# A change to a kernel

A Trainium2 kernel in raw Bass. Each change is traced through the code before it is run; then its result is given, and at the end why.

## The inputs

From the reference program:

~~~python
kernel_name = 'mk_flamingo_gated_d4_seqx_r8_f17b95'
~~~

The reference program's inputs, by name, type and shape:

~~~text
x: float32 [16, 64, 128]
ctx_1024: float32 [16, 64, 128]
mask_BxS_ff1: float32 [16, 64]
mask_BxS2_ik0: int32 [16, 64]
g_xattn: float32 [4]
g_ffn: float32 [4]
L0_ffn_gate_w: float32 [8, 128]
L0_ffn_gate_b: float32 [8]
L0_ffn_w1: float32 [8, 128, 512]
L0_ffn_b1: float32 [8, 512]
L0_ffn_w2: float32 [8, 512, 128]
L0_ffn_b2: float32 [8, 128]
L1_xattn_wq: float32 [128, 128]
L1_xattn_bq: float32 [128]
L1_xattn_wk: float32 [128, 128]
L1_xattn_bk: float32 [128]
L1_xattn_wv: float32 [128, 128]
L1_xattn_bv: float32 [128]
L1_xattn_wo: float32 [128, 128]
L1_xattn_bo: float32 [128]
L1_ffn_Wg: float32 [8, 128]
L1_ffn_W1: float32 [8, 352, 128]
L1_ffn_W2: float32 [8, 128, 352]
L1_ffn_W3: float32 [8, 352, 128]
L2_xattn_Ws: float32 [128, 128]
L2_xattn_W: float32 [128, 128]
L2_xattn_w: float32 [128, 1]
L2_xattn_b: float32 [1, 128]
L2_xattn_Wcw: float32 [1, 128]
L2_xattn_bcw: float32 [1]
L2_xattn_Wcb: float32 [1, 128]
L2_xattn_bcb: float32 [1]
L2_ffn_Wg: float32 [16, 128]
L2_ffn_W1: float32 [16, 128, 128]
L2_ffn_b1: float32 [16, 128]
L2_ffn_W2: float32 [16, 128, 128]
L2_ffn_b2: float32 [16, 128]
L2_ffn_W3: float32 [16, 128, 128]
L2_ffn_b3: float32 [16, 128]
L3_xattn_W_q: float32 [128, 128]
L3_xattn_W_k: float32 [128, 128]
L3_xattn_W_v: float32 [128, 128]
L3_xattn_W_o: float32 [128, 128]
L3_ffn_shared_up: float32 [1, 128, 512]
L3_ffn_shared_down: float32 [1, 512, 128]
L3_ffn_routed_up: float32 [8, 128, 512]
L3_ffn_routed_down: float32 [8, 512, 128]
L3_ffn_router_w: float32 [128, 8]
~~~

## The kernel

This version passes the check below. Parts that the changes do not touch are left out, as marked.

~~~python
from contextlib import ExitStack
import numpy as np
import concourse.bass as bass
from concourse import mybir
F32 = mybir.dt.float32
F32R = mybir.dt.float32r
BF16 = mybir.dt.bfloat16
I32 = mybir.dt.int32
ACT = mybir.ActivationFunctionType
ALU = mybir.AluOpType
AX = mybir.AxisListType.X
P = 128
B, S = 16, 64
T = B * S
TILES = T // P
HALF = T // 2
HT = TILES // 2
HEADS, HD = 16, 8
PAIRS = B // 2
EPS = 1e-5
DECAY = 0.9
NEG = -1e30
# ... lines 23 to 40 left out
    def run(self, eng, body):
        body(0)
        if self.loop_end > 1:
            with eng.Fori(1, self.loop_end) as it:
                body(it)
        for it in range(max(self.loop_end, 1), self.bodies):
            body(it)
MOES = [
    Moe(0, 8, 512, False, 2, 2, biases=5),
    Moe(1, 8, 352, True, 2, 2),
    Moe(2, 16, 128, True, 4, 4, biases=3),
    Moe(3, 9, 512, False, 2, 2, routed=8),
]
PACKS = {
    "p_first": {"gates": (8,), "ident": (P,), "cen": (P,)},
    "p_attn1": {"rope": (4, S), "hmask": (4,), "rmask": (4,), "abias": (7,), "attn1": (6, P), "wg0": (8,), "gb0": (8,)},
    "p_rest": {"attn3": (6, P), "wg1": (8,), "wg2": (16,), "before": (4, 4), "wg3": (8,), "l2w": (2, P), "l2pad": (63,), "l2uv": (2, 158), "l2b": (3,),
               "perm": (P,)},
    "p_bf16": {"ident16": (P,), "sel8": (8, P), "sel16": (16, P)},
}
def bcast(ap, dim, count):
    shape = list(ap.shape)
    return ap.unsqueeze(dim).broadcast_to(shape[:dim] + [count] + shape[dim:])
def flamingo(nc, a, out):
    ctx = ExitStack()
    with ctx:
        def sb(name, shape, dt=F32):
            return ctx.enter_context(nc.sbuf_tensor(name, shape, dt))
        def sem(name):
            return ctx.enter_context(nc.semaphore(name))
# ... lines 71 to 73 left out
        n_lo = sb("n_lo", [P, T], F32R)
        xc = sb("xc", [P, T])
        sq = sb("sq", [P, T])
        diag = sb("diag", [P, T])
        ctxT = sb("ctxT", [P, T])
        kT = [sb("kT1", [P, T]), sb("kT3", [P, T])]
        vblk = [sb("vblk1", [P, B, 8, 18]), sb("vblk3", [P, B, 8, 18])]
        txt = sb("txt", [P, T])
        uv = sb("uv", [P, 2, S])
        work = sb("work", [P, 12 * T])
        wslot = max(m.width * m.unroll for m in MOES)
        w_f32 = sb("w_f32", [P, wslot])
# ... lines 86 to 105 left out
        rope, hmask, rmask, perm = packed["rope"], packed["hmask"], packed["rmask"], packed["perm"]
        wqk1, wqk3, abias, l2w = packed["attn1"], packed["attn3"], packed["abias"], packed["l2w"]
        l2pad, l2uvpad, l2b = packed["l2pad"], packed["l2uv"], packed["l2b"]
        ident16, sel = packed["ident16"], {8: packed["sel8"], 16: packed["sel16"]}
        wg, gb0 = [packed[f"wg{m.layer}"] for m in MOES], packed["gb0"]
# ... lines 111 to 113 left out
        minus_half = sb("minus_half", [P, TILES])
        qmask = sb("qmask", [P, S], I32)
        mbias = sb("mbias", [P, 2, S])
        var_eps = sb("var_eps", [P, TILES])
        rstd = sb("rstd", [P, TILES])
        rt = {k: sb(f"rt_{k}", [P, TILES * 16]) for k in ("lg", "cur", "e", "top8", "above", "equal", "rank", "chosen", "w")}
        rt_m = sb("rt_m", [P, 4, 4 * TILES])
        gsp = sb("gsp", [P, TILES, 3 * 16], BF16)
        gT = sb("gT", [P, T], BF16)
        mx = sb("mx", [P, 2, HEADS])
        rsum = sb("rsum", [P, 2, HEADS])
        ao = sb("ao", [P, 2, P])
        st2 = sb("st2", [P, 6, 8])
        ps = ctx.enter_context(nc.psum_tensor("ps", [P, 8, 512], F32))
        kexp = work[:, 0:4 * T].rearrange("p (b h k) -> p b h k", b=B, h=4)
        q_rows = work[:, 4 * T:8 * T].rearrange("p (r t) -> p r t", r=4)
        s_sub = work[:, 8 * T:10 * T].rearrange("p (r c) -> p r c", r=2)
        p_exp, p_tr = y_g, g_sb
        qT, aoT = xc, sq
        SCB = (2, 0)
        DOTS = (6, 5)
        KBANK = ((6, 6), (0, 2))
        VBANK = (6, 0)
        sums = work[:, 0:6 * T].rearrange("p (r c) -> p r c", r=3)
        tanhs = work[:, 6 * T:12 * T].rearrange("p (r c) -> p r c", r=3)
        in_x, in_ctx = sem("in_x"), sem("in_ctx")
        in_pack = {name: sem(f"in_{name}") for name in (*PACKS, "mask")}
        consts = sem("consts")
        tg_ready, zeros = sem("tg_ready"), sem("zeros")
        dve_link, pool_link = sem("dve_link"), sem("pool_link")
        x_done = [sem("x_done0"), sem("x_done1")]
        ln = {k: sem(f"ln_{k}") for k in ("mean", "xc", "sq", "var", "eps", "rstd", "diag", "bc", "n", "hi", "lo")}
        pre = {k: sem(f"pre_{k}") for k in ("kv", "scan", "proj", "k", "v", "vcp", "txt", "txtcp", "uv", "uvcp", "wo")}
        at = {k: sem(f"at_{k}") for k in ("q", "qT", "q_rows_lo", "q_rows_hi", "kexp", "sc", "max", "sub", "exp", "tr", "trcp", "pv", "ao", "aot", "aocp", "proj")}
        x2 = {k: sem(f"x2_{k}") for k in ("feat", "fb", "sumA", "sumB", "tanh", "dot", "soft", "exp", "wb", "tw", "d", "bc")}
        once = {k: sem(f"rt_{k}") for k in ("logit", "cur", "e", "w", "gsp", "gtr", "gT")}
        mo = [{k: sem(f"m{m.layer}_{k}") for k in ["g_full", "gcp", "hid", "act", "hi", "h_ready", "h_used", "gate", "acc", "whu", "whd", "wlu", "wld"]
              + ["mul"] * m.gated + ["xn"] * (m.layer == 3)} for m in MOES]
        w_in = [[sem(f"w{m.layer}_in{u}") for u in range(m.unroll)] for m in MOES]
        s_out = sem("s_out")
        def route_view(name, width):
            return rt[name][:, 0:TILES * width].rearrange("p (c e) -> p c e", e=width)
        def linker(eng, s):
            count = [0]
            def link(ins):
                count[0] += 1
                ins.then_inc(s, 1)
                eng.wait_ge(s, count[0])
            return link
        def half(t):
            return slice(t * HALF, (t + 1) * HALF)
        def gate_parts(m, eng, link):
            E = m.routed
            w = route_view("w", E)
            part = [gsp[:, :, r * E:(r + 1) * E] for r in range(3)]
            eng.wait_ge(once["w"], m.layer + 1)
            link(eng.tensor_copy(part[0], w))
            link(eng.tensor_tensor(w, w, part[0], ALU.subtract))
            link(eng.tensor_copy(part[1], w))
            link(eng.tensor_tensor(w, w, part[1], ALU.subtract))
            eng.tensor_copy(part[2], w).then_inc(once["gsp"], 1)
        POOL_SUMS = [g for g in range(2 * B) if (g % 3 == 2 if g < 12 else g % 2 == 1)]
        def sum_of(g):
            b, f = g // 2, (g // 2) * S + 32 * (g % 2)
            return (sums[:, g % 3].rearrange("p (f s) -> p f s", s=S), bcast(xc[:, f:f + 32], 2, S), bcast(txt[:, b * S:(b + 1) * S], 1, 32))
        block = ctx.enter_context(nc.Block())
        @block.sync
        def _(sp):
            sp.dma_start(x[:, :], a["xT"]).then_inc(in_x, 16)
            sp.dma_start(packed["p_first"][:, :], a["p_first"]).then_inc(in_pack["p_first"], 16)
            sp.dma_start(ctxT[:, :], a["ctxT"]).then_inc(in_ctx, 16)
            sp.dma_start(packed["p_attn1"][:, :], a["p_attn1"]).then_inc(in_pack["p_attn1"], 16)
            sp.dma_start(packed["p_rest"][:, :], a["p_rest"]).then_inc(in_pack["p_rest"], 16)
            def load(m, u, e):
                dst = w_f32[:, u * m.width:(u + 1) * m.width]
                src = a[f"w{m.layer}"][bass.ds(e, 1)].rearrange("e p w -> (e p) w")
                sp.dma_start(dst, src).then_inc(w_in[m.layer][u], 16)
            for m in MOES:
                if m.layer:
                    sp.wait_ge(mo[m.layer - 1]["wld"], MOES[m.layer - 1].experts)
                for u in range(m.unroll):
                    load(m, u, u)
                if m.layer == 0:
                    sp.dma_start(packed["p_bf16"][:, :].bitcast(mybir.dt.uint16), a["p_bf16"]).then_inc(in_pack["p_bf16"], 16)
                    sp.dma_start(qmask[:, :], a["mask_rows"]).then_inc(in_pack["mask"], 16)
                def body(it):
                    for u in range(m.unroll):
                        if not isinstance(it, int) or (it + 1) * m.unroll + u < m.experts:
                            sp.wait_ge(mo[m.layer]["wld"], it * m.unroll + u + 1)
                            load(m, u, (it + 1) * m.unroll + u)
                m.run(sp, body)
            for t in range(2):
                sp.wait_ge(x_done[t], 8)
                sp.dma_start(out[:, half(t)], x[:, half(t)]).then_inc(s_out, 16)
            sp.wait_ge(s_out, 32)
        @block.tensor
        def _(pe):
            def keep_busy(count, bank):
                for _ in range(count):
                    pe.matmul(ps[:, bank], ident16, sel[8].rearrange("p e c -> p (e c)")[:, 0:HALF], start=True, stop=True)
            def norm_mean(j, t):
                if j:
                    pe.wait_ge(x_done[t], j)
                pe.matmul(ps[:, t], cen_w, x[:, half(t)], start=True, stop=True).then_inc(ln["mean"], 1)
            def norm_var(j, t):
                pe.wait_ge(ln["sq"], 2 * j + t + 1)
                for i in range(HT):
                    c = t * HT + i
                    mm = pe.matmul(ps[:, 2 + t, i:i + 1], sq[:, c * P:(c + 1) * P], var_w[:, :], start=True, stop=True)
                mm.then_inc(ln["var"], 1)
            def norm_spread(j, t):
                pe.wait_ge(ln["diag"], 2 * j + t + 1)
                pe.matmul(ps[:, 4 + t], ones_w[:, :], diag[:, half(t)], start=True, stop=True).then_inc(ln["bc"], 1)
            def logits(m, t):
                E = m.routed
                pe.wait_ge(ln["n"], 2 * (2 * m.layer + 1) + t + 1)
                for c in range(t * HT, (t + 1) * HT):
                    mm = pe.matmul(ps[:, 6, c * E:(c + 1) * E], n[:, c * P:(c + 1) * P], wg[m.layer], start=True, stop=True)
                mm.then_inc(once["logit"], 1)
            def norm(j, between=None):
# ... lines 234 to 243 left out
                for t in range(2):
                    norm_spread(j, t)
                pe.wait_ge(ln["xc"], 2 * j + 2)
            def norm_rest(j):
                keep_busy(2, 3)
                norm_mean(j, 1)
                keep_busy(3, 3)
                if j != 5:
                    norm_spread(j, 0)
                norm_var(j, 1)
                logits(MOES[j // 2], 0)
                keep_busy(4, 7)
                norm_spread(j, 1)
                pe.wait_ge(ln["xc"], 2 * j + 2)
            def prepare_keys(i, t):
                w, bank = (wqk1, wqk3)[i], KBANK[i][t]
                pe.matmul(ps[:, bank], w[:, 2], ctxT[:, half(t)], start=True, stop=True)
                pe.matmul(ps[:, bank + 1], w[:, 3], ctxT[:, half(t)], start=True, stop=True).then_inc(pre["proj"], 1)
            def prepare_values(i, q, part=None):
                w, r = (wqk1, wqk3)[i], 4 * i + q
                if q >= 2 and not part:
                    pe.wait_ge(pre["vcp"], r - 1)
                for b in range(4 * q + 2 * (part or 0), 4 * q + (2 if part == 0 else 4)):
                    for h2 in range(2):
                        mm = pe.matmul(ps[h2 * S:(h2 + 1) * S, VBANK[i] + q % 2, (b % 4) * P:(b % 4 + 1) * P],
                                       ctxT[:, b * S:(b + 1) * S], w[:, 4], start=True, stop=True)
                if part != 0:
                    mm.then_inc(pre["v"], 1)
            def prepare_text():
                for t in range(2):
                    pe.matmul(ps[:, 6 + t], l2w[:, 0], ctxT[:, half(t)], start=True, stop=True).then_inc(pre["txt"], 1)
            def prepare_weighted(r, part):
                for b in range(B // 2 * part, B // 2 * (part + 1)):
                    mm = pe.matmul(ps[:, 7, r * S:(r + 1) * S], l2uvpad[:, r, 30 - 2 * b:30 - 2 * b + P], ctxT[:, b * S:(b + 1) * S],
                                   start=(b == 0), stop=(b == B - 1))
                if part:
                    mm.then_inc(pre["uv"], 1)
            def attention(i):
                w = (wqk1, wqk3)[i]
                for t in range(2):
                    pe.wait_ge(ln["n"], 2 * (2, 6)[i] + t + 1)
                    if t == 1:
                        pe.wait_ge(ln["n"], 2 * (2, 6)[i] + 2)
                    pe.matmul(ps[:, 4 * t], w[:, 0], n[:, half(t)], start=True, stop=True)
                    pe.matmul(ps[:, 4 * t + 1], w[:, 1], n[:, half(t)], start=True, stop=True).then_inc(at["q"], 1)
                if i == 0:
                    prepare_values(0, 2)
                    prepare_values(0, 3)
                base = PAIRS * i
                def scores(p):
# ... lines 294 to 299 left out
                    for r in range(4):
                        cols = slice(256 * (r % 2), 256 * (r % 2) + 256)
                        for b in range(2):
                            c = p * P + b * S
                            mm = pe.matmul(ps[b * S:(b + 1) * S, SCB[p % 2] + r // 2, cols], q_rows[:, r, c:c + S],
                                           kexp[:, 2 * p + b], start=True, stop=True)
                    mm.then_inc(at["sc"], 1)
                def turn(p):
                    g = base + p
                    pe.wait_ge(at["exp"], g + 1)
                    if p == 0:
                        pe.wait_ge(at["qT"], 2 * i + 2)
                    for hp in range(8):
                        if hp % 4 == 0 and g:
                            pe.wait_ge(at["trcp"], 2 * g - 1 + hp // 4)
                        mm = pe.transpose(ps[:, 4 + hp // 4, (hp % 4) * P:(hp % 4 + 1) * P],
                                          p_exp[:, p % 2, hp * P:(hp + 1) * P], ident)
                        if hp % 4 == 3:
                            mm.then_inc(at["tr"], 1)
                def values(p):
                    g = base + p
                    if g:
                        pe.wait_ge(at["ao"], g)
                    for hp in range(8):
                        if hp % 4 == 0:
                            pe.wait_ge(at["trcp"], 2 * g + 1 + hp // 4)
                        for b in range(2):
                            mm = pe.matmul(ps[b * S:(b + 1) * S, 6, hp * 18:(hp + 1) * 18],
                                           p_tr[:, p % 2, hp * P + b * S:hp * P + (b + 1) * S],
                                           vblk[i][:, 2 * p + b, hp], start=True, stop=True)
                    mm.then_inc(at["pv"], 1)
                def turn_out(p):
                    g = base + p
                    pe.wait_ge(at["ao"], g + 1)
                    if g:
                        pe.wait_ge(at["aocp"], g)
                    if p == HT:
                        pe.wait_ge(x_done[0], (3, 7)[i])
                    pe.transpose(ps[:, 7, 0:P], ao[:, p % 2], ident).then_inc(at["aot"], 1)
                def project(t):
                    pe.wait_ge(at["aocp"], base + HT * (t + 1))
                    pe.wait_ge(pre["wo"], i + 1)
                    pe.matmul(ps[:, 7], w[:, 5], aoT[:, half(t)], start=True, stop=True).then_inc(at["proj"], 1)
                scores(0)
                scores(1)
                for p in range(PAIRS):
                    turn(p)
                    if p + 2 < PAIRS:
                        scores(p + 2)
                    if p == PAIRS - 1:
                        norm_mean((3, 7)[i], 0)
                    if p == HT + 2:
                        turn_out(HT)
                    values(p)
                    if p == HT + 1:
                        project(0)
                    elif p:
                        turn_out(p - 1)
                norm_var((3, 7)[i], 0)
                turn_out(PAIRS - 1)
                project(1)
            def weights_out(t, r):
                pe.wait_ge(x2["d"], 2 * t + r + 1)
                pe.matmul(ps[:, (0, 6)[t] + r], ones_w[:, :], (diag, sq)[r][:, half(t)], start=True, stop=True).then_inc(x2["bc"], 1)
            def pair_sums():
                pe.wait_ge(pre["txtcp"], 2)
                for t in range(2):
                    pe.wait_ge(ln["n"], 2 * 4 + t + 1)
                    pe.matmul(ps[:, t], l2w[:, 1], n[:, half(t)], start=True, stop=True).then_inc(x2["feat"], 1)
                for g in range(2 * B):
                    if g in (4, 5):
                        prepare_keys(1, g - 4)
                    if 8 <= g < 16:
                        if g == 8:
                            pe.wait_ge(pre["k"], 4)
                        prepare_values(1, (g - 8) // 2, g % 2)
                    if 16 <= g < 20:
                        prepare_weighted((g - 16) // 2, g % 2)
                    if g == 29:
                        pe.wait_ge(pre["vcp"], 8)
                    if g in (29, 30):
                        weights_out(0, g - 29)
                    pe.wait_ge(x2["tanh"], g + 1)
                    for q in range(4):
                        mm = pe.matmul(ps[32 * q:32 * q + 32, DOTS[g // B]], l2pad[:, 31 - g:63 - g],
                                       tanhs[:, g % 3, q * 512:(q + 1) * 512], start=(g % B == 0), stop=(g % B == B - 1))
                    mm.then_inc(x2["dot"], 1)
                norm_mean(5, 0)
                norm_var(5, 0)
                keep_busy(8, 3)
                norm_spread(5, 0)
                keep_busy(4, 3)
                for r in range(2):
                    weights_out(1, r)
            def moe(m):
                s, L = mo[m.layer], m.layer
                j, N, U, E = 2 * L + 1, m.n, m.unroll, m.routed
                def wap(w, u, lo, size, rows=P):
                    return w[0:rows, u * m.width + lo:u * m.width + lo + size]
                def products(dst, u, lo, size, rows, hi, low, first=True, last=True):
                    passes = [(w_hi, hi), (w_hi, low), (w_lo, hi)]
                    for c, (wt, mv) in enumerate(passes):
                        for i in range(len(dst)):
                            mm = pe.matmul(dst[i], wap(wt, u, lo, size, rows), mv[i],
                                           start=(first and c == 0), stop=(last and c == 2))
                    return mm
                def up(it, k):
                    u, sl, step = (k // N) % U, k % 2, it * m.steps + k
# ... lines 408 to 438 left out
                def spread(it, k):
                    e = it * U + k // N
                    if isinstance(it, int) and e == 0:
                        pe.wait_ge(once["gT"], m.layer + 1)
                    else:
                        pe.wait_ge(s["gcp"], e)
                    for t in range(2):
                        mm = pe.matmul(ps[:, 6 + t], sel[E][:, bass.ds(e, 1)].rearrange("p a c -> p (a c)"), gT[:, half(t)], start=True, stop=True)
                    mm.then_inc(s["g_full"], 1)
                if L == 0:
# ... lines 449 to 457 left out
                def turn_gates():
                    if L == 0:
                        pe.wait_ge(in_pack["p_bf16"], 16)
                    pe.wait_ge(once["gsp"], L + 1)
                    for c in range(TILES):
                        mm = pe.transpose(ps[0:3 * E, 7].bitcast(BF16)[:, c * P:(c + 1) * P], gsp[:, c, 0:3 * E], ident16)
                    mm.then_inc(once["gtr"], 1)
# ... lines 465 to 488 left out
            def second_keys():
                pe.wait_ge(pre["k"], 1)
                prepare_keys(0, 1)
# ... lines 492 to 507 left out
        def _(act):
            def norm_square(j, t):
                act.wait_ge(ln["mean"], 2 * j + t + 1)
                act.activation(sq[:, half(t)], ps[:, t], ACT.Square).then_inc(ln["sq"], 1)
            def norm_copy(j, t):
                act.copy(xc[:, half(t)], ps[:, t]).then_inc(ln["xc"], 1)
            def norm_high(j, t):
                act.wait_ge(ln["n"], 2 * j + t + 1)
                act.copy(n_hi[:, half(t)], n[:, half(t)]).then_inc(ln["hi"], 1)
            def norm(j):
                for t in range(2):
                    norm_square(j, t)
                for t in range(2):
                    norm_copy(j, t)
                if j % 2:
                    for t in range(2):
                        norm_high(j, t)
            def norm_rest(j):
                norm_square(j, 1)
                norm_copy(j, 1)
                for t in range(2):
                    norm_high(j, t)
            def split_hi(m, it, k):
# ... lines 531 to 535 left out
                o = u * m.width
                act.copy(w_hi[:, o:o + m.up], w_f32[:, o:o + m.up]).then_inc(s["whu"], 1)
                if m.biases:
                    act.copy(w_hi[:, o + m.up:o + m.split], w_f32[:, o + m.up:o + m.split])
                    if not (isinstance(it, int) and e < U):
                        act.wait_ge(s["gate"], m.gates * (e - U + 1))
                    act.copy(w_bias[:, u, 0:m.biases], w_f32[:, o + m.split:o + m.width]).then_inc(s["whd"], 1)
                else:
                    act.copy(w_hi[:, o + m.up:o + m.split], w_f32[:, o + m.up:o + m.split]).then_inc(s["whd"], 1)
            def first_weights(m):
                if m.layer:
                    act.wait_ge(mo[m.layer - 1]["h_used"], MOES[m.layer - 1].down_total)
                for u in range(m.unroll):
                    split_hi(m, 0, u)
            def prepare_text():
                for t in range(2):
                    act.wait_ge(pre["txt"], t + 1)
                    act.copy(txt[:, half(t)], ps[:, 6 + t]).then_inc(pre["txtcp"], 1)
            def attention(i):
                base = PAIRS * i
                def out_copy(p):
                    act.wait_ge(at["aot"], base + p + 1)
                    if i == 0:
                        ins = act.activation(aoT[:, p * P:(p + 1) * P], ps[:, 7, 0:P], ACT.Identity, bias=abias[:, 6:7])
                    else:
                        ins = act.copy(aoT[:, p * P:(p + 1) * P], ps[:, 7, 0:P])
                    ins.then_inc(at["aocp"], 1)
                for t in range(2):
# ... lines 564 to 567 left out
                for p in range(PAIRS):
# ... lines 569 to 571 left out
                    act.activation(p_exp[:, p % 2], s_sub[:, p % 2], ACT.Exp).then_inc(at["exp"], 1)
                    if p >= 2:
                        out_copy(p - 2)
                    for hh in range(2):
                        act.wait_ge(at["tr"], 2 * (base + p) + hh + 1)
                        if base + p >= 2:
                            act.wait_ge(at["pv"], base + p - 1)
                        act.copy(p_tr[:, p % 2, half(hh)], ps[:, 4 + hh]).then_inc(at["trcp"], 1)
                    if p == PAIRS - 1:
                        norm_square((3, 7)[i], 0)
                out_copy(PAIRS - 2)
                norm_copy((3, 7)[i], 0)
                out_copy(PAIRS - 1)
            def softmax_exp(t):
                act.wait_ge(x2["soft"], t + 1)
                act.activation(h_act[:, 0, 0:512], h_act[:, 1, 0:512], ACT.Exp).then_inc(x2["exp"], 1)
            def weights_tanh(t):
                act.wait_ge(x2["wb"], t + 1)
                for r in range(2):
                    act.activation(st2[:, 4 + r], st2[:, 2 + r], ACT.Tanh, bias=l2b[:, 1 + r:2 + r]).then_inc(x2["tw"], 1)
            def pair_sums():
                for g in range(2 * B):
                    if g == 20:
                        softmax_exp(0)
                    if g == 26:
                        weights_tanh(0)
                    of_pool = len([p for p in POOL_SUMS if p <= g])
                    if g in POOL_SUMS:
                        act.wait_ge(x2["sumB"], of_pool)
                    else:
                        act.wait_ge(x2["sumA"], g + 1 - of_pool)
                    if g >= 3:
                        act.wait_ge(x2["dot"], g - 2)
                    act.activation(tanhs[:, g % 3], sums[:, g % 3], ACT.Tanh).then_inc(x2["tanh"], 1)
                norm_square(5, 0)
                norm_copy(5, 0)
                softmax_exp(1)
                weights_tanh(1)
            def moe(m):
                s, L = mo[m.layer], m.layer
                N, U, E = m.n, m.unroll, m.routed
                if L == 2:
                    act.wait_ge(once["logit"], 2 * (m.layer + 1))
                    act.activation(route_view("e", E), ps[:, 6, 0:TILES * E].rearrange("p (c e) -> p c e", e=E), ACT.Sigmoid).then_inc(once["e"], 1)
                else:
                    act.wait_ge(once["cur"], (1, 2, 0, 3)[m.layer])
                    act.activation(route_view("e", E), route_view("cur", E), ACT.Exp).then_inc(once["e"], 1)
                def hidden(it, k):
                    step, sl = it * m.steps + k, k % 2
                    act.wait_ge(s["hid"], step + 1)
                    if m.biases and k % N == 0:
                        act.wait_ge(s["whd"], it * U + k // N + 1)
                    if not (isinstance(it, int) and step < 2):
                        act.wait_ge(s["h_ready"], step - 1)
                    if m.gated:
                        size = m.chunks[(k % N) // 2][1]
                        kw = {"bias": w_bias[:, (k // N) % U, 0:1]} if L == 2 else {}
                        act.activation(h_act[0:size, sl, 0:HALF], ps[0:size, 2 * sl], ACT.Silu, **kw).then_inc(s["act"], 1)
                    else:
                        kw = {"bias": w_bias[:, (k // N) % U, k % N:k % N + 1]} if L == 0 else {}
                        act.activation(h_act[:, sl], ps[:, 2 * sl:2 * sl + 2].rearrange("p a c -> p (a c)"), ACT.Gelu, **kw).then_inc(s["act"], 1)
                def high(it, k):
                    step, sl, size = it * m.steps + k, k % 2, m.chunks[(k % N) // 2][1]
                    act.wait_ge(s["mul"], step + 1)
                    if not (isinstance(it, int) and step < 2):
                        act.wait_ge(s["h_used"], step - 1)
                    act.copy(h_hi[0:size, sl, 0:HALF], h_act[0:size, sl, 0:HALF]).then_inc(s["hi"], 1)
                def gates(it, k):
                    e = it * U + k
                    act.wait_ge(s["g_full"], e + 1)
                    if not (isinstance(it, int) and e < 2):
                        act.wait_ge(s["gate"], m.gates * (e - 1))
                    act.copy(g_sb[:, k % 2], ps[:, 6:8].rearrange("p a c -> p (a c)")).then_inc(s["gcp"], 1)
                def copy_gates():
                    act.wait_ge(once["gtr"], L + 1)
                    act.wait_ge(zeros, 1)
                    act.copy(gT[0:3 * E, :], ps[0:3 * E, 7].bitcast(BF16)).then_inc(once["gT"], 1)
                lag = 4 if m.act_high else 3
                def after(it, k):
                    if isinstance(it, int) and it == 0 and k == N and L != 2:
                        copy_gates()
                    e = (k - 1) // N if (k - 1) % N == N - 1 else None
                    if e is not None and not (isinstance(it, int) and not 0 <= it * U + e < E):
                        gates(it, e)
                    e = (k - lag) // N if (k - lag) % N == N - 1 else None
                    if e is not None and not (isinstance(it, int) and not U <= it * U + e + U < m.experts):
                        split_hi(m, it, e + U)
                def body(it):
                    for k in range(m.steps):
                        if isinstance(it, int) and it == 0 and k == 2 and L == 2:
                            copy_gates()
                        if not isinstance(it, int) or it * m.steps + k < m.total:
                            hidden(it, k)
                            if m.act_high and not (isinstance(it, int) and it == 0 and k == 0):
                                high(it, k - 1)
                        after(it, k)
# ... lines 668 to 673 left out
            act.wait_ge(in_pack["p_first"], 16)
            act.activation(tg, tg, ACT.Tanh).then_inc(tg_ready, 1)
            act.wait_ge(in_ctx, 16)
            act.activation(diag[:, :], ctxT[:, :], ACT.Square).then_inc(pre["kv"], 1)
# ... lines 678 to 698 left out
        def _(dve):
            link = linker(dve, dve_link)
            def norm_eps(j, t):
                dve.wait_ge(ln["var"], 2 * j + t + 1)
                dve.tensor_scalar(var_eps[:, t * HT:(t + 1) * HT], ps[:, 2 + t, 0:HT], EPS, None, ALU.add).then_inc(ln["eps"], 1)
            def norm_diag(j, t):
                dve.wait_ge(ln["rstd"], 2 * j + t + 1)
                dve.tensor_tensor(diag[:, half(t)].rearrange("p (c k) -> p c k", k=P), bcast(ident, 1, HT),
                                  bcast(rstd[:, t * HT:(t + 1) * HT], 2, P), ALU.mult).then_inc(ln["diag"], 1)
            def norm_out(j, t):
                dve.wait_ge(ln["bc"], 2 * j + t + 1)
                dve.wait_ge(ln["xc"], 2 * j + t + 1)
                dve.tensor_tensor(n[:, half(t)], xc[:, half(t)], ps[:, 4 + t], ALU.mult).then_inc(ln["n"], 1)
            def norm_low(j, t):
                dve.wait_ge(ln["hi"], 2 * (j // 2) + t + 1)
                dve.tensor_tensor(n_lo[:, half(t)], n[:, half(t)], n_hi[:, half(t)].bitcast(F32), ALU.subtract).then_inc(ln["lo"], 1)
            def norm(j, between=None):
                for step in (norm_eps, norm_diag, norm_out) + (norm_low,) * (j % 2):
                    if between and step is norm_out:
                        between()
                    for t in range(2):
                        step(j, t)
            def norm_rest(j):
                if j != 5:
                    norm_diag(j, 0)
                    norm_out(j, 0)
                norm_eps(j, 1)
                norm_low(j, 0)
                norm_diag(j, 1)
                norm_out(j, 1)
                norm_low(j, 1)
            def rotate(dst, t, banks, tab, bias):
                v = dst[:, half(t)].rearrange("p (b s) -> p b s", s=S)
                tmp = y_g[:, t, 0:HALF].rearrange("p (b s) -> p b s", s=S)
                b0 = abias[:, bias:bias + 1] if bias is not None else 0.0
                b1 = abias[:, bias + 1:bias + 2] if bias is not None else 0.0
                dve.scalar_tensor_tensor(v, ps[:, banks].rearrange("p (b s) -> p b s", s=S), b0, bcast(rope[:, tab], 1, 8), ALU.add, ALU.mult)
                link(dve.scalar_tensor_tensor(tmp, ps[:, banks + 1].rearrange("p (b s) -> p b s", s=S), b1, bcast(rope[:, tab + 1], 1, 8), ALU.add, ALU.mult))
                return dve.tensor_tensor(v, v, tmp, ALU.add)
            def prepare_keys(i, t):
                dve.wait_ge(pre["proj"], 2 * i + t + 1)
                rotate(kT[i], t, KBANK[i][t], 2, 2 if i == 0 else None).then_inc(pre["k"], 1)
            def prepare_values(i, q):
                r = 4 * i + q
                dve.wait_ge(pre["v"], r + 1)
                if r == 0:
                    dve.wait_ge(zeros, 1)
                for h2 in range(2):
                    rows = slice(64 * h2, 64 * h2 + 64)
                    src = ps[rows, VBANK[i] + q % 2].rearrange("p (b h c d) -> p (b h) c d", b=4, h=8, c=2)[:, :, h2]
                    dst = vblk[i][rows, 4 * q:4 * q + 4].rearrange("p b h (c d) -> p (b h) c d", c=2)[:, :, h2, 0:8]
                    ins = dve.tensor_copy(dst, src)
                ins.then_inc(pre["vcp"], 1)
            def attention(i):
# ... lines 753 to 760 left out
                def soft(p):
                    g = base + p
                    dve.wait_ge(at["sc"], g + 1)
                    sc = ps[:, SCB[p % 2]:SCB[p % 2] + 2].rearrange("p a (h k) -> p (a h) k", k=S)
                    dve.tensor_reduce(mx[:, p % 2], sc, AX, ALU.max).then_inc(at["max"], 1)
                    dve.wait_ge(at["max"], g + 1)
                    if g >= 2:
                        dve.wait_ge(at["exp"], g - 1)
                    dve.tensor_tensor(s_sub[:, p % 2].rearrange("p (h k) -> p h k", k=S), sc, bcast(mx[:, p % 2], 2, S),
                                      ALU.subtract).then_inc(at["sub"], 1)
                def output(p):
                    g = base + p
                    dve.wait_ge(at["pv"], g + 1)
                    o = ps[:, 6, 0:144].rearrange("p (h c) -> p h c", c=9)
                    link(dve.reciprocal(rsum[:, p % 2], o[:, :, 8]))
                    if g >= 2:
                        dve.wait_ge(at["aot"], g - 1)
                    dve.tensor_tensor(ao[:, p % 2].rearrange("p (h d) -> p h d", d=HD), o[:, :, 0:HD], bcast(rsum[:, p % 2], 2, HD),
                                      ALU.mult).then_inc(at["ao"], 1)
                def update(t):
                    dve.wait_ge(at["proj"], 2 * i + t + 1)
                    bo = abias[:, 5:6] if i == 0 else 0.0
                    dve.scalar_tensor_tensor(x[:, half(t)], ps[:, 7], bo, x[:, half(t)], ALU.add, ALU.add).then_inc(x_done[t], 1)
# ... lines 784 to 799 left out
            def softmax(t):
                dve.wait_ge(x2["dot"], B * (t + 1))
                link(dve.tensor_tensor(raw, ps[:, DOTS[t]].rearrange("p (f s) -> p f s", s=S), bcast(mbias[:, 1], 1, 8), ALU.add))
                link(dve.tensor_reduce(st2[:, 0], raw, AX, ALU.max))
                dve.tensor_tensor(raw, raw, bcast(st2[:, 0], 2, S), ALU.subtract).then_inc(x2["soft"], 1)
            def share(t):
                dve.wait_ge(x2["exp"], t + 1)
                link(dve.tensor_reduce(st2[:, 0], e3, AX, ALU.add))
                link(dve.reciprocal(st2[:, 1], st2[:, 0]))
            def weigh(t, r):
                dve.wait_ge(pre["uvcp"], 1)
                link(dve.tensor_tensor(t3, e3, bcast(uv[:, r], 1, 8), ALU.mult))
                link(dve.tensor_reduce(st2[:, 2 + r], t3, AX, ALU.add))
                if r == 0:
                    return
                for r in range(2):
                    ins = dve.tensor_tensor(st2[:, 2 + r], st2[:, 2 + r], st2[:, 1], ALU.mult)
                ins.then_inc(x2["wb"], 1)
            def scale_rows(t, r):
                dve.wait_ge(x2["tw"], 2 * t + r + 1)
                rows = slice(t * P // 2, (t + 1) * P // 2)
                link(dve.tensor_scalar(st2[:, 2 + r], st2[:, 4 + r], tg[:, 2:3], None, ALU.mult))
                dve.tensor_tensor((diag, sq)[r][:, half(t)].rearrange("p (c f) -> p c f", f=8), bcast(perm[:, rows], 2, 8),
                                  bcast(st2[:, 2 + r], 1, P // 2), ALU.mult).then_inc(x2["d"], 1)
            def update(t):
                dve.wait_ge(x2["bc"], 2 * t + 1)
                link(dve.tensor_tensor(xc[:, half(t)], n[:, half(t)], ps[:, (0, 6)[t]], ALU.mult))
                dve.wait_ge(x2["bc"], 2 * t + 2)
                link(dve.tensor_tensor(xc[:, half(t)], xc[:, half(t)], ps[:, (0, 6)[t] + 1], ALU.add))
                dve.tensor_tensor(x[:, half(t)], x[:, half(t)], xc[:, half(t)], ALU.add).then_inc(x_done[t], 1)
            def pair_sums():
                for t in range(2):
                    dve.wait_ge(x2["feat"], t + 1)
                    dve.tensor_scalar(xc[:, half(t)], ps[:, t], l2b[:, 0:1], None, ALU.add).then_inc(x2["fb"], 1)
                dve.wait_ge(x2["fb"], 2)
                dve.wait_ge(pre["txtcp"], 2)
                for g in range(2 * B):
                    if g in (7, 8):
                        prepare_keys(1, g - 7)
                    if g in (11, 13, 15, 17):
                        prepare_values(1, (g - 11) // 2)
                    if g == 3:
                        dve.tensor_scalar(wqk3[:, 5], wqk3[:, 5], tg[:, 3:4], None, ALU.mult).then_inc(pre["wo"], 1)
                        dve.wait_ge(in_pack["mask"], 16)
                        link(dve.tensor_scalar(mbias[:, 0], qmask[:, :], -1.0, 1.0, ALU.mult, ALU.add))
                        link(dve.tensor_scalar(mbias[:, 1], mbias[:, 0], NEG, None, ALU.mult))
                    if g == 22:
                        dve.wait_ge(pre["uv"], 2)
                        dve.tensor_copy(uv[:, :, :], ps[:, 7, 0:2 * S].rearrange("p (r s) -> p r s", r=2)).then_inc(pre["uvcp"], 1)
                    if g == 19:
                        softmax(0)
                    if g == 22:
                        share(0)
                    if g in (23, 24):
                        weigh(0, g - 23)
                    if g in (27, 28):
                        scale_rows(0, g - 27)
                    if g == 31:
                        update(0)
                    if g in POOL_SUMS:
                        continue
                    if g >= 3:
                        dve.wait_ge(x2["tanh"], g - 2)
                    dve.tensor_tensor(*sum_of(g), ALU.add).then_inc(x2["sumA"], 1)
                softmax(1)
                norm_eps(5, 0)
                share(1)
                for r in range(2):
                    weigh(1, r)
                norm_diag(5, 0)
                for r in range(2):
                    scale_rows(1, r)
                norm_out(5, 0)
                update(1)
            def top(cur, count, width, chosen):
                top8, need = route_view("top8", 8), rt_m[:, 1, 0:TILES]
                above, equal, rank = (route_view(k, width) for k in ("above", "equal", "rank"))
                for c in range(TILES):
                    ins = dve.max(top8[:, c], cur[:, c])
                link(ins)
                least = bcast(top8[:, :, count - 1], 2, width)
                dve.tensor_tensor(equal, cur, least, ALU.is_equal)
                link(dve.tensor_tensor(above, cur, least, ALU.is_gt))
                dve.tensor_reduce(need, above, AX, ALU.add)
                link(dve.tensor_tensor_scan(rt["rank"][:, 0:TILES * width], starts[width][:, :], rt["equal"][:, 0:TILES * width], 0.0, ALU.mult, ALU.add))
                link(dve.tensor_tensor(rank, rank, bcast(need, 2, width), ALU.add))
                link(dve.scalar_tensor_tensor(equal, rank, float(count), equal, ALU.is_le, ALU.mult))
                link(dve.tensor_tensor(chosen, above, equal, ALU.add))
            def route(m):
                s, L, E = mo[m.layer], m.layer, m.routed
                e, cur, w, chosen = (route_view(k, E) for k in ("e", "cur", "w", "chosen"))
                if L == 2:
# ... lines 892 to 897 left out
                    higher, same = (route_view(k, 16).rearrange("p c (g k) -> p c g k", g=4) for k in ("above", "equal"))
                    mine, others = bcast(best, 3, 4), bcast(best, 2, 4)
                    dve.tensor_tensor(higher, others, mine, ALU.is_gt)
                    link(dve.tensor_tensor(same, others, mine, ALU.is_equal))
                    link(dve.tensor_tensor(same, same, bcast(packed["before"], 1, TILES), ALU.mult))
                    link(dve.tensor_tensor(same, same, higher, ALU.add))
                    link(dve.tensor_reduce(rank, same, AX, ALU.add))
                    link(dve.tensor_scalar(rank, rank, 1.5, -4.0, ALU.is_gt, ALU.mult))
                    link(dve.tensor_tensor(cur4, e4, bcast(rank, 3, 4), ALU.add))
                    top(cur, 4, 16, chosen)
                else:
                    top(cur, m.topk, E, chosen)
            def weigh_chosen(m):
                s, L, E = mo[m.layer], m.layer, m.routed
                e, w, chosen = (route_view(k, E) for k in ("e", "w", "chosen"))
                dve.wait_ge(once["e"], m.layer + 1)
                total, inv = rt_m[:, 0, 0:TILES], rt_m[:, 1, 0:TILES]
                link(dve.tensor_tensor(w, e, chosen, ALU.mult))
                link(dve.tensor_reduce(total, e if L == 3 else w, AX, ALU.add))
                link(dve.reciprocal(inv, total))
                link(dve.tensor_scalar(inv, inv, tg[:, 4 + L:5 + L], 2.5 if L == 2 else 1.0, ALU.mult, ALU.mult))
                dve.tensor_tensor(w, w, bcast(inv, 2, E), ALU.mult).then_inc(once["w"], 1)
            def moe(m):
                s, L = mo[m.layer], m.layer
                N, U, E = m.n, m.unroll, m.routed
# ... lines 923 to 942 left out
                if L == 0:
                    dve.wait_ge(once["logit"], 2 * (m.layer + 1))
                    link(dve.tensor_tensor(route_view("lg", E), lg, bcast(gb0, 1, TILES), ALU.add))
                    lg = route_view("lg", E)
                if L != 2:
                    dve.wait_ge(once["logit"], 2 * (m.layer + 1))
                    link(dve.tensor_reduce(rt_m[:, 3, 0:TILES], lg, AX, ALU.max))
                    dve.tensor_tensor(cur, lg, bcast(rt_m[:, 3, 0:TILES], 2, E), ALU.subtract).then_inc(once["cur"], 1)
                if L == 2:
                    route(m)
# ... lines 953 to 1044 left out
        def _(pool):
            link = linker(pool, pool_link)
            def norm(j):
                for t in range(2):
                    r = slice(t * HT, (t + 1) * HT)
                    pool.wait_ge(ln["eps"], 2 * j + t + 1)
                    pool.tensor_tensor(rstd[:, r], var_eps[:, r], minus_half[:, r], ALU.pow).then_inc(ln["rstd"], 1)
            def split_lo(m, it, k):
                s, U = mo[m.layer], m.unroll
                u, e = k % U, it * U + k
                o = u * m.width
                for hi, lo, c0, c1 in (("whu", "wlu", 0, m.up), ("whd", "wld", m.up, m.split)):
                    pool.wait_ge(s[hi], e + 1)
                    pool.tensor_tensor(w_lo[:, o + c0:o + c1], w_f32[:, o + c0:o + c1], w_hi[:, o + c0:o + c1].bitcast(F32),
                                       ALU.subtract).then_inc(s[lo], 1)
            def first_weights(m):
                for u in range(m.unroll):
                    split_lo(m, 0, u)
            def expand_keys(i, q):
                src = kT[i][:, 4 * q * S:4 * (q + 1) * S].rearrange("p (b k) -> p b k", b=4)
                pool.tensor_tensor(kexp[:, 4 * q:4 * q + 4], bcast(src, 2, 4), bcast(bcast(hmask, 2, S), 1, 4), ALU.mult).then_inc(at["kexp"], 1)
            def pair_sums():
                pool.wait_ge(x2["fb"], 2)
                pool.wait_ge(pre["txtcp"], 2)
                for g in POOL_SUMS:
                    if g >= 3:
                        pool.wait_ge(x2["tanh"], g - 2)
                    pool.tensor_tensor(*sum_of(g), ALU.add).then_inc(x2["sumB"], 1)
            def moe(m, then=None):
                s, U = mo[m.layer], m.unroll
                if m.layer != 2:
                    gate_parts(m, pool, link)
                if then:
                    then()
                if m.layer == 3:
                    pool.wait_ge(s["xn"], 1)
                def accumulate(it, k):
                    e = it * U + k
                    pool.wait_ge(s["gate"], m.gates * (e + 1))
                    if not (isinstance(it, int) and e == 0):
                        pool.wait_ge(s["acc"], e)
                    pool.tensor_tensor(x[:, :], x[:, :], y_g[:, k % 2], ALU.add).then_inc(s["acc"], 1)
                def body(it):
                    for k in range(U):
                        if isinstance(it, int) and it * U + k >= m.experts - 1:
                            break
                        accumulate(it, k)
                        if not isinstance(it, int) or it * U + k + U < m.experts:
                            split_lo(m, it, k + U)
                m.run(pool, body)
            for i in range(2):
                link(pool.memset(vblk[i][:].rearrange("p b h c -> p (b h c)"), 0.0))
                for h2 in range(2):
                    ones = vblk[i][64 * h2:64 * h2 + 64].rearrange("p b h (c d) -> p (b h) c d", c=2)[:, :, h2, 8:9]
                    link(pool.memset(ones, 1.0))
            pool.memset(gT[:, :], 0.0).then_inc(zeros, 1)
            pool.wait_ge(consts, 1)
            norm(0)
            first_weights(MOES[0])
            norm(1)
            pool.wait_ge(in_pack["p_attn1"], 16)
            pool.wait_ge(pre["k"], 2)
            for q in range(2):
                expand_keys(0, q)
# ... lines 1109 to 1116 left out
            norm(5)
            pool.wait_ge(pre["k"], 4)
            for q in range(2):
                expand_keys(1, q)
# ... lines 1121 to 1125 left out
def constants():
# ... lines 1127 to 1144 left out
    c["before"] = np.tile(np.tril(np.ones((4, 4), np.float32), -1).reshape(1, 16), (P, 1))
# ... lines 1146 to 1150 left out
    c["perm"] = perm
    return c
def kernel(**inputs):
    import concourse.bacc as bacc
# ... lines 1155 to 1157 left out
    def rows(v):
        return np.tile(v.reshape(1, -1), (P, 1))
    def chunked(w):
        e, h, d = w.shape
        c = -(-h // P)
        w = np.concatenate([w, np.zeros((e, c * P - h, d), w.dtype)], axis=1)
        return w.reshape(e, c, P, d).transpose(0, 2, 1, 3).reshape(e, P, c * d)
    def tr(w):
        return w.transpose(0, 2, 1)
    def col(v):
        return v.reshape(v.shape[0], -1, P).transpose(0, 2, 1)
    swap = np.arange(P) ^ 1
    def attention_weights(wq, wk, wv, wo):
        return np.stack([wq.T, wq[swap].T, wk.T, wk[swap].T, wv.T, wo.T], axis=1)
# ... lines 1172 to 1197 left out
    arr["mask_rows"] = f(np.tile(np.repeat(i["mask_BxS2_ik0"], 2, axis=0), (4, 1)))
    nc = bacc.Bacc("TRN2", target_bir_lowering=False, num_devices=1)
    aps = {k: nc.dram_tensor(f"in_{k}", v.shape, mybir.dt.from_np(v.dtype), kind="ExternalInput").ap() for k, v in arr.items()}
    out = nc.dram_tensor("out_xT", (P, T), F32, kind="ExternalOutput").ap()
# ... lines 1202 to 1205 left out
~~~

## The check

Each version is built for the chip and then run in the instruction-level simulator with its race detector on. The run must end, and the outputs must be finite and agree with the reference within bounds. A version can fail by a data race, a semaphore race, a deadlock, NaN or inf, wrong values, a read of memory that it has not written, or a refusal by the build. The simulator fills memory that was never written with NaN and refuses most reads of bytes that still belong to an earlier tile.

## Change 1, to the kernel above

~~~diff
--- before.py
+++ after.py
@@ -132,10 +132,10 @@
         qT, aoT = xc, sq
         SCB = (2, 0)
         DOTS = (6, 5)
-        KBANK = ((6, 6), (0, 2))
+        KBANK = ((6, 6), (0, 4))
+        FEAT = (2, 3)
         VBANK = (6, 0)
-        sums = work[:, 0:6 * T].rearrange("p (r c) -> p r c", r=3)
-        tanhs = work[:, 6 * T:12 * T].rearrange("p (r c) -> p r c", r=3)
+        pairs = work[:, 0:12 * T].rearrange("p (r c) -> p r c", r=6)
         in_x, in_ctx = sem("in_x"), sem("in_ctx")
         in_pack = {name: sem(f"in_{name}") for name in (*PACKS, "mask")}
         consts = sem("consts")
@@ -173,9 +173,9 @@
             link(eng.tensor_tensor(w, w, part[1], ALU.subtract))
             eng.tensor_copy(part[2], w).then_inc(once["gsp"], 1)
         POOL_SUMS = [g for g in range(2 * B) if (g % 3 == 2 if g < 12 else g % 2 == 1)]
-        def sum_of(g):
-            b, f = g // 2, (g // 2) * S + 32 * (g % 2)
-            return (sums[:, g % 3].rearrange("p (f s) -> p f s", s=S), bcast(xc[:, f:f + 32], 2, S), bcast(txt[:, b * S:(b + 1) * S], 1, 32))
+        def sum_of(g, features):
+            b, f = g // 2, (g // 2) % (B // 2) * S + 32 * (g % 2)
+            return (pairs[:, g % 6].rearrange("p (f s) -> p f s", s=S), bcast(features[:, f:f + 32], 2, S), bcast(txt[:, b * S:(b + 1) * S], 1, 32))
         block = ctx.enter_context(nc.Block())
         @block.sync
         def _(sp):
@@ -365,7 +365,7 @@
                 pe.wait_ge(pre["txtcp"], 2)
                 for t in range(2):
                     pe.wait_ge(ln["n"], 2 * 4 + t + 1)
-                    pe.matmul(ps[:, t], l2w[:, 1], n[:, half(t)], start=True, stop=True).then_inc(x2["feat"], 1)
+                    pe.matmul(ps[:, FEAT[t]], l2w[:, 1], n[:, half(t)], start=True, stop=True).then_inc(x2["feat"], 1)
                 for g in range(2 * B):
                     if g in (4, 5):
                         prepare_keys(1, g - 4)
@@ -382,7 +382,7 @@
                     pe.wait_ge(x2["tanh"], g + 1)
                     for q in range(4):
                         mm = pe.matmul(ps[32 * q:32 * q + 32, DOTS[g // B]], l2pad[:, 31 - g:63 - g],
-                                       tanhs[:, g % 3, q * 512:(q + 1) * 512], start=(g % B == 0), stop=(g % B == B - 1))
+                                       pairs[:, g % 6, q * 512:(q + 1) * 512], start=(g % B == 0), stop=(g % B == B - 1))
                     mm.then_inc(x2["dot"], 1)
                 norm_mean(5, 0)
                 norm_var(5, 0)
@@ -590,6 +590,9 @@
                 for r in range(2):
                     act.activation(st2[:, 4 + r], st2[:, 2 + r], ACT.Tanh, bias=l2b[:, 1 + r:2 + r]).then_inc(x2["tw"], 1)
             def pair_sums():
+                for t in range(2):
+                    act.wait_ge(x2["feat"], t + 1)
+                    act.copy(xc[:, half(t)], ps[:, FEAT[t]]).then_inc(x2["fb"], 1)
                 for g in range(2 * B):
                     if g == 20:
                         softmax_exp(0)
@@ -600,9 +603,7 @@
                         act.wait_ge(x2["sumB"], of_pool)
                     else:
                         act.wait_ge(x2["sumA"], g + 1 - of_pool)
-                    if g >= 3:
-                        act.wait_ge(x2["dot"], g - 2)
-                    act.activation(tanhs[:, g % 3], sums[:, g % 3], ACT.Tanh).then_inc(x2["tanh"], 1)
+                    act.activation(pairs[:, g % 6], pairs[:, g % 6], ACT.Tanh, bias=l2b[:, 0:1]).then_inc(x2["tanh"], 1)
                 norm_square(5, 0)
                 norm_copy(5, 0)
                 softmax_exp(1)
@@ -828,12 +829,10 @@
                 link(dve.tensor_tensor(xc[:, half(t)], xc[:, half(t)], ps[:, (0, 6)[t] + 1], ALU.add))
                 dve.tensor_tensor(x[:, half(t)], x[:, half(t)], xc[:, half(t)], ALU.add).then_inc(x_done[t], 1)
             def pair_sums():
-                for t in range(2):
-                    dve.wait_ge(x2["feat"], t + 1)
-                    dve.tensor_scalar(xc[:, half(t)], ps[:, t], l2b[:, 0:1], None, ALU.add).then_inc(x2["fb"], 1)
-                dve.wait_ge(x2["fb"], 2)
                 dve.wait_ge(pre["txtcp"], 2)
                 for g in range(2 * B):
+                    if g % B == 0:
+                        dve.wait_ge(x2["fb"], g // B + 1)
                     if g in (7, 8):
                         prepare_keys(1, g - 7)
                     if g in (11, 13, 15, 17):
@@ -858,9 +857,9 @@
                         update(0)
                     if g in POOL_SUMS:
                         continue
-                    if g >= 3:
-                        dve.wait_ge(x2["tanh"], g - 2)
-                    dve.tensor_tensor(*sum_of(g), ALU.add).then_inc(x2["sumA"], 1)
+                    if g >= 6:
+                        dve.wait_ge(x2["dot"], g - 5)
+                    dve.tensor_tensor(*sum_of(g, ps[:, FEAT[g // B]]), ALU.add).then_inc(x2["sumA"], 1)
                 softmax(1)
                 norm_eps(5, 0)
                 share(1)
@@ -1067,9 +1066,9 @@
                 pool.wait_ge(x2["fb"], 2)
                 pool.wait_ge(pre["txtcp"], 2)
                 for g in POOL_SUMS:
-                    if g >= 3:
-                        pool.wait_ge(x2["tanh"], g - 2)
-                    pool.tensor_tensor(*sum_of(g), ALU.add).then_inc(x2["sumB"], 1)
+                    if g >= 6:
+                        pool.wait_ge(x2["dot"], g - 5)
+                    pool.tensor_tensor(*sum_of(g, xc[:, half(g // B)]), ALU.add).then_inc(x2["sumB"], 1)
             def moe(m, then=None):
                 s, U = mo[m.layer], m.unroll
                 if m.layer != 2:
~~~

### Trace

1. Hunks in order.
- Constants: `KBANK[1]` goes from (0, 2) to (0, 4). `FEAT = (2, 3)` is new. `sums` and `tanhs` (3 slots each) become `pairs` (6 slots over `work`).
- `sum_of` takes `features`. Its column index is now local to a half, and its slot is g % 6.
- PE: the feature matmul writes banks 2 and 3, and the dot matmul reads `pairs[:, g % 6]`.
- ACT: two copies go from FEAT to `xc` with `fb` increments. Tanh works in place with bias `l2b[:, 0:1]`, and its `dot` wait goes.
- DVE: the feature evacuation and its `feat` and `fb` waits go. A `fb` wait is added at g = 0 and 16, the `tanh` wait becomes a `dot` wait, and the feature operand is PSUM.
- Pool: it gets the same `dot` wait, and its features come from `xc[:, half(g // B)]`.

2. Shapes. `work` has 12 * 1024 = 12288 columns, so six slots hold 2048 each. This matches 32 * 64 in `sum_of` and q * 512 for q up to 3. For g = 0, f = 0. For g = 15, b = 7 and f = 448 + 32 = 480, ending at 512. For g = 16, b = 8, b % 8 = 0 and f = 0 in the second half. For g = 31, f = 480 again. `txt` keeps the full b, so columns reach 1024. Every index is in bounds and selects the old data.

3. Is bank 2 or 3 free when the feature matmuls write? Earlier, norm(4) puts its variance in banks 2 + t, and DVE reads it in `norm_eps`. PE waits `ln["n"]` at 9 and then 10. `norm_out(4, t)` follows `bc`, `diag`, `rstd` and `eps` for that t, so the `norm_eps(4, t)` read has finished before bank 2 + t is written. The chain of increments closes it.

4. Does anything overwrite banks 2 and 3 while DVE still reads features? PE writes inside the loop are:
- `prepare_keys(1, 0)`: banks 0 and 1.
- `prepare_keys(1, 1)`: banks 4 and 5.
- `prepare_values(1, q)`: banks 0 and 1.
- `prepare_weighted`: bank 7.
- `weights_out(0, r)`: banks 0 and 1.
- dots: banks 6 and 5.

None touches 2 or 3. After the loop, `norm_var(5, 0)` writes 2 and `keep_busy(8, 3)` writes 3. The last DVE feature read is g = 30 (31 is Pool's). Its `sumA` feeds ACT, and PE has passed `tanh` 32 by then. Ordered.

5. The new key banks 4 and 5. Their former reader is `norm_out(4, t)`, covered by `n` at 10. The later writer of bank 5 is the second dot group at g = 16. PE at g = 8 executes `pe.wait_ge(pre["k"], 4)`, so both rotations have read their banks. The first matmul in each of the four quadrants at g = 16 has `start=True`, which clears old accumulation state. Banks 0 and 1 at g = 4 were last read by ACT's `norm_copy(4)`. `norm_out` waited `ln["xc"]`, and PE waited `n`. Closed.

6. Can ACT and DVE collide on a PSUM bank? The Trainium skill's PSUM page states that two engines' reads of one bank and quadrant also collide. ACT copies bank 2 and increments `fb` to 1, then copies bank 3 and increments it to 2. DVE waits 1 at g = 0 and reads bank 2 for g = 0..15. It waits 2 at g = 16 before reading bank 3. Both waits stand before the `continue`, so Pool's entries cannot skip them. PE writing bank 3 while ACT reads bank 2 involves different banks. No collision.

7. `xc` users. ACT overwrites half t after `feat` t + 1. That matmul followed `n`, so the `norm_out` read of `xc` is over. Pool waits `fb` 2 before any read. Overwrite at the end: DVE `update(0)` at g = 31 waits `bc`, which PE raises after tanh 29, hence after every Pool sum with g < 16. `update(1)` waits `bc` 3, raised after PE has seen tanh 32, so Pool's reads of half 1 are done. ACT's `norm_copy(5, 0)` follows mean and `x_done[0]`. Closed.

8. Slot recycling. g = 6 writes slot 0 after `dot` ≥ 1, which is the dot of g = 0. g = 17 waits 12, the dot of g = 11 in slot 5. g = 31 waits 26, the dot of g = 25 in slot 1. Each dot followed tanh of its slot, so read and in-place write are both complete. ACT's tanh needs no `dot` wait because its own sum already followed the old dot. PE waits `tanh` g + 1 before reading. DVE and Pool counts remain separate: `sumA` and `sumB` each have one incrementer.

9. First use of all six slots. They cover `kexp`, `q_rows` and `s_sub` of attention(0). The writers wait `fb`, which follows PE's feature matmul, after attention's matmuls in PE program order. The TensorE page says matmuls complete in program order. ACT's reads of `s_sub` raised `at["exp"]`, which PE waited on in `turn`. The lines that write `q_rows` and part of `scores` are left out, but the views predate the change and lay within the old `sums` and `tanhs`.

10. Last use. `expand_keys(1, q)` rewrites slot 0 (`kexp` quarters 0 and 1 cover columns 0 to 2T). PE reads slot 0 at g = 30. Could Pool be early? It runs `norm(5)` first, waiting `eps` 11. `norm_eps(5, 0)` follows `softmax(1)`, which waits `dot` 32. Ordered. `s_sub` of attention(1) is also written by DVE after that wait.

11. Bias and its load. Both sums now lack `l2b[:, 0:1]`, and ACT adds it inside tanh for all g, so the value is tanh(feature + text + bias) as before. ACT's first read of `l2b` comes after `feat`. PE had by then used `l2w`, from the same `p_rest` DMA, and txt likewise depended on it. No PE wait for that pack is in the printed lines, but its reads of `l2w` need the pack to have landed. The per-partition bias pointer is a legal ScalarE operand. DVE has one PSUM input and one SBUF input, inside the limit of one. Pool's operands are all SBUF.

12. Deadlock with the changed waits.
- DVE g = 7 needs PE's g = 4, hence tanh 4, from sums 0..3.
- PE g = 8 needs DVE's g = 8 rotation, after sums 6 and 7 that need dots 1 and 2.
- PE g = 12 needs `vcp` 5 from DVE g = 11, after sum 10 with dot 5.
- DVE g = 19 waits dot 16, which needs Pool's sum 15 with dot 10.
- ACT g = 20 needs `soft` from DVE g = 19.
- ACT g = 26 needs `wb` from DVE g = 24.
- DVE g = 27 needs ACT at 26, with sums up to 25 available.
- PE g = 30 needs `d` 2 from DVE g = 28.
- DVE g = 31 needs PE's g = 30 top, with tanh 30 and Pool's sum 29 with dot 24.

Every wait points to earlier work.

13. No fault was found. The riskiest new access is DVE's long-lived feature read from banks 2 and 3, beside ACT's copy and before PE's reuse. `dve.wait_ge(x2["fb"], g // B + 1)` and PE's `tanh` wait close it. The residual risk lies in unseen uses of removed names. The forecast is a pass.

Verdict before the run: it passes the check (chance of passing: 90 in 100).

### Result

The version passed the check. It also gave the right result on a Trainium2 chip.

## Why change 1 passed

A near version failed with a data race:

~~~text
PsumBankConflict: PSUM bank conflict (core 0): DVE READ(ps) and the earlier Activation READ(ps) both use PSUM bank 2, partitions 0-31, and nothing orders them: the earlier instruction is Activation instruction #217 and engine DVE is only synchronized with Activation instructions through #204.
Prior Instruction I-3945 : ACT TensorCopy wait:S[x2_feat]>=1 out=[dt.float32@xc_set:[[1024, 128], [1, 512]]] in=[dt.float32@ps_set+1024:[[4096, 128], [1, 512]]]  update:S[x2_fb]++1
[cut]
~~~

From that version to this one:

~~~diff
--- before.py
+++ after.py
@@ -830,7 +830,8 @@
                 dve.tensor_tensor(x[:, half(t)], x[:, half(t)], xc[:, half(t)], ALU.add).then_inc(x_done[t], 1)
             def pair_sums():
-                dve.wait_ge(x2["feat"], 2)
                 dve.wait_ge(pre["txtcp"], 2)
                 for g in range(2 * B):
+                    if g % B == 0:
+                        dve.wait_ge(x2["fb"], g // B + 1)
                     if g in (7, 8):
                         prepare_keys(1, g - 7)
~~~

The change lets two engines read the feature banks. ACT's `act.copy(xc[:, half(t)], ps[:, FEAT[t]])` evacuates banks 2 and 3 for Pool, and DVE's sums read the same banks directly through `sum_of(g, ps[:, FEAT[g // B]])`. The rule, stated by both the message and the PSUM page, is that two engines may not touch one bank and 32-partition quadrant at once, even when both only read.

The line that keeps this right is `dve.wait_ge(x2["fb"], g // B + 1)`. The ACT copy of bank 2 raises `fb` to 1 before DVE's g = 0 sum. The copy of bank 3 raises it to 2 before g = 16. Neither 0 nor 16 is in `POOL_SUMS`, and the wait stands ahead of the `continue`.

The near version has `dve.wait_ge(x2["feat"], 2)` there. That shows PE's matmuls done but says nothing of ACT's copy, which itself waits only on `feat`. The message names the pair: a DVE read of bank 2 against I-3945, the ACT copy from offset 1024 (2 * 512) that updates `x2_fb`. DVE was synchronized with ACT only through #204, while the copy is #217.

The trace in hindsight. The forecast was right. Step 6 decided it: it asked whether ACT and DVE could collide on a bank, cited the read-read rule and closed it with the `fb` wait that the near version lacks. Step 12's wait chain is borne out, since the run ended. Step 9 rested on left-out lines for the `q_rows` writers and part of `scores`. Step 11 inferred from PE's use of `l2w` that the `p_rest` load had landed. The pass settles the order of both for the simulator, and the separate chip run gave the right result.

To carry over. When an operand is moved from an SBUF copy to the PSUM bank being copied, check that a new reader on another engine is ordered with the copy, for example by a wait for the copying engine's own increment, and not just with the matmul, because two engines' unordered reads of one bank and quadrant also conflict.
